# A change to a kernel

A Trainium2 kernel in Tile for eight cores. Each change is traced through the code before it is run; then its result is given, and at the end why.

## The inputs

From the reference program:

~~~python
kernel_name = 'mk_vit_tower_d1_tok_img256_e98e00'
~~~

The reference program's inputs, by name, type and shape, before any split over the cores:

~~~text
x: bfloat16 [4, 64, 512, 64]
L0_tok_W: bfloat16 [256, 1152]
L0_attn_Wq: bfloat16 [256, 256]
L0_attn_bq: bfloat16 [256]
L0_attn_Wk: bfloat16 [256, 256]
L0_attn_bk: bfloat16 [256]
L0_attn_Wv: bfloat16 [256, 256]
L0_attn_bv: bfloat16 [256]
L0_attn_decay: bfloat16 [256]
L0_attn_ln1_g: bfloat16 [256]
L0_attn_ln1_b: bfloat16 [256]
L0_attn_W1: bfloat16 [1024, 256]
L0_attn_b1: bfloat16 [1024]
L0_attn_W2: bfloat16 [256, 1024]
L0_attn_b2: bfloat16 [256]
L0_attn_ln2_g: bfloat16 [256]
L0_attn_ln2_b: bfloat16 [256]
L0_ffn_router_w: bfloat16 [8, 256]
L0_ffn_w1: bfloat16 [8, 256, 256]
L0_ffn_b1: bfloat16 [8, 256]
L0_ffn_w2: bfloat16 [8, 256, 256]
L0_ffn_b2: bfloat16 [8, 256]
~~~

## The kernel

This version passes the check below. Parts that the changes do not touch are left out, as marked.

~~~python
import ml_dtypes
import numpy as np
import concourse.bass as bass
from concourse import mybir
from concourse.libnrt import PhysicalAddress
from concourse.replica_groups import get_dma_mask_from_physical, logical_to_physical_core_id
BF = mybir.dt.bfloat16
F32 = mybir.dt.float32
ACTF = mybir.ActivationFunctionType
ALU = mybir.AluOpType
ENG = mybir.EngineType
GROUPS = [list(range(8))]
EPS = 1e-5
NCH = 4
EVEN = [("r", 0), ("r", 2), ("r", 4), ("r", 6), ("r", 8), ("i", 2), ("i", 4), ("i", 6)]
ODD = [("r", 1), ("r", 3), ("r", 5), ("r", 7), ("i", 1), ("i", 3), ("i", 5), ("i", 7)]
def input_shard_spec():
    return {"x": (("core_a", "core_b"), None, None, "hbm")}
def _table():
    items = EVEN + ODD
    co = np.zeros((2, 64, 8, 4, 2), np.float32)
    for ch in range(8):
        for a in range(2):
            kind, f = items[2 * ch + a]
            for r in range(4):
                for h in range(2):
                    th = 2 * np.pi * f * (h * 4 + r) / 16
                    co[a, :, ch, r, h] = (np.cos(th) if kind == "r" else -np.sin(th)) / 4
    return np.concatenate([np.eye(128, dtype=np.float32), co.reshape(128, 64)], 1).astype(ml_dtypes.bfloat16)
def _route(arm, src, dst):
    base = arm.logical - arm.logical % 8
    node = arm.pa.node_id
    a = logical_to_physical_core_id(base + src, node)
    b = logical_to_physical_core_id(base + dst, node)
    pa = PhysicalAddress.from_phys(b)
    return dict(pid=pa.pnc, routing_id=pa.rid, dma_engine_mask=get_dma_mask_from_physical(a, b))
def _incs(arm, src, dst):
    return bin(_route(arm, src, dst)["dma_engine_mask"]).count("1")
class Sched:
    LAT = 150.0
    def __init__(self, tags):
        self.ops, self.last_w, self.readers, self.users, self.tag_of = [], {}, {}, {}, {}
        self.tags = tags
        self.bonus = 0.0
    def add(self, eng, dur=None, emit=None, r=(), w=(), alloc=None, post=0.0):
        k = len(self.ops)
        alloc = [] if alloc is None else [alloc] if not isinstance(alloc, list) else alloc
        for key, tag in alloc:
            self.tag_of[key] = tag
            w = list(w) + [key]
        preds = set()
        for key in r:
            preds.update(self.last_w.get(key, ()))
            if key in self.tag_of:
                self.users.setdefault(key, []).append(k)
            self.readers.setdefault(key, []).append(k)
        for key in w:
            preds.update(self.last_w.get(key, ()))
            preds.update(self.readers.get(key, ()))
            if key in self.tag_of:
                self.users.setdefault(key, []).append(k)
            self.last_w[key] = [k]
            self.readers[key] = []
        preds.discard(k)
        alts = [(eng, dur, emit)] if isinstance(eng, str) else eng
        self.ops.append(dict(alts=alts, dur=min(a[1] for a in alts), preds=preds, alloc=alloc, post=post, bonus=self.bonus))
    def run(self, t0=0.0, free0=None, win={}, fill=None):
        ops = self.ops
        n = len(ops)
        succ = [[] for _ in range(n)]
        for k, o in enumerate(ops):
            for p in o["preds"]:
                succ[p].append(k)
        prio = [0.0] * n
        for k in range(n - 1, -1, -1):
# ... lines 76 to 80 left out
        free = dict(free0 or {})
# ... lines 82 to 89 left out
        while avail:
# ... lines 91 to 93 left out
            for k in avail:
                o = ops[k]
                full = [t for _, t in o["alloc"] if not slots[t]]
                for t in full:
                    held[t] = max(held.get(t, -1e18), prio[k] + o["bonus"])
# ... lines 99 to 115 left out
            for key in uses[k]:
                left[key] -= 1
                rel[key] = max(rel[key], f + o["post"] + self.LAT)
                if left[key] == 0:
                    slots[self.tag_of[key]].append(rel[key])
            avail.discard(k)
            out.append((s, k, alt))
            for x in succ[k]:
                same = all(a[0] == eng for a in ops[x]["alts"])
                lat = (60.0 if eng != "PE" else 0.0) if same else self.LAT
                ready[x] = max(ready[x], f + o["post"] + lat)
                npred[x] -= 1
# ... lines 128 to 131 left out
        out.sort(key=lambda a: (a[0], a[1]))
        if fill:
            emit, until = fill
            pe = [a for a in out if a[2][0] == "PE"]
            for a, b in zip(pe, pe[1:]):
                t = a[0] + a[2][1]
                for q in range(int((b[0] - t) * 0.6 / 300.0) if t < until else 0):
                    out.append((t + 1.0 + q, n, ("PE", 300.0, emit)))
            out.sort(key=lambda a: (a[0], a[1]))
        for _, _, alt in out:
            alt[2]()
        return free
def kernel(tc, ins, outs):
    nc = tc.nc
    out = outs[0]
    x = ins["x"]
    pe, act, dve, pool, sp = nc.tensor, nc.scalar, nc.vector, nc.gpsimd, nc.sync
    import contextlib
    with contextlib.ExitStack() as es:
        const = es.enter_context(tc.sbuf_pool(name="const", bufs=1))
        small = es.enter_context(tc.sbuf_pool(name="small", bufs=4))
        QA = (0,)
        PS = {"mm": 2, "tr": 2, "tk": 2, "mo": 2}
        psum_cm = contextlib.ExitStack()
        psp = {t: psum_cm.enter_context(tc.psum_pool(name="psa_" + t, bufs=b)) for t, b in PS.items()}
        dram = es.enter_context(tc.tile_pool(name="dram", bufs=2, space=bass.MemoryType.DRAM))
        every = [dram.tile([4, 7, 32, 256 * n], BF, name="every%d" % u, bufs=1) for u, n in enumerate((4, 4, 4, 1, 1, 1, 1))]
        early_cm = tc.sbuf_pool(name="early", bufs=1)
        early = early_cm.__enter__()
        def etile(shape, dt, name, **kw):
            return early.tile(shape, dt, name=name, **kw)
        def ctile(shape, dt, name):
            return const.tile(shape, dt, name=name)
        T = {}
        def ps(key, tag, shape, dt):
            T[key] = psp[tag].tile(shape, dt, name="p_" + tag, tag=tag)
            return T[key]
        tab = ctile([128, 192], BF, "tab")
        tab_d = nc.inline_tensor(_table(), name="own_tab")
        sp.dma_start(out=tab[:], in_=tab_d[:, :])
        ident = tab[:, 0:128]
        wtok = etile([128, 2, 1152], BF, "wtok")
        for a in range(2):
            (act, sp)[a].dma_start(out=wtok[:, a], in_=ins["L0_tok_W"][a * 128:(a + 1) * 128, :])
        xst = etile([128, 64, 4, 32], BF, "xst")
        xs = etile([128, 4, 4, 17, 32], BF, "xs")
        xv = x[0].rearrange("c (m h r) v -> h c m (r v)", h=2, r=4)
        vrow = etile([48, 128], BF, "vrow")
        vecs = [("decay", "L0_attn_decay", 2), ("g1", "L0_attn_ln1_g", 2), ("be1", "L0_attn_ln1_b", 2),
                ("bk", "L0_attn_bk", 2), ("bv", "L0_attn_bv", 2), ("bq", "L0_attn_bq", 2),
# ... lines 182 to 186 left out
        for nm, key, n in vecs:
            vcol[nm] = row
            src = ins[key]
            src = (src.rearrange("e f -> (e f)") if len(src.shape) == 2 else src).rearrange("(a p) -> a p", p=128)
            vdma.append((row, n, src))
            row += n
        NE = vcol["b1"]
        NV = row
        vrow2 = ctile([24, 128], BF, "vrow2")
        wnat = {}
        for q in range(4):
# ... lines 198 to 201 left out
            if q < 3:
                nm = ("Wk", "Wv", "Wq")[q]
                wnat[nm] = etile([128, 2, 256], BF, nm + "n")
                sp.dma_start(out=wnat[nm][:], in_=ins["L0_attn_" + nm].rearrange("(a p) k -> p a k", p=128))
        xe = ctile([128, 32], BF, "xe")
# ... lines 207 to 209 left out
        sp.dma_start(out=rwn[:], in_=ins["L0_ffn_router_w"][:, :])
        for lo, n, src in vdma[8:]:
            sp.dma_start(out=vrow2[lo - NE:lo - NE + n, :], in_=src)
        w1n = ctile([128, 8, 256], BF, "w1n")
        sp.dma_start(out=w1n[:], in_=ins["L0_attn_W1"].rearrange("(a p) k -> p a k", p=128))
# ... lines 215 to 222 left out
        sp.dma_start(out=ew1[:], in_=ins["L0_ffn_w1"].rearrange("e (a p) k -> p e a k", p=128))
        sp.dma_start(out=ew2[:], in_=ins["L0_ffn_w2"].rearrange("e (a p) k -> p e a k", p=128))
        hq = ctile([128, NCH, 4, 256], BF, "hq")
        rho = ctile([128, NCH, 4], F32, "rho")
        su1 = ctile([128, NCH, 4], F32, "su1")
        mu0 = ctile([128, NCH, 4], F32, "mu0")
        qd = ctile([128, 2, 2048], BF, "qd")
        rl = ctile([128, 2, 2048], BF, "rl")
        cprev = ctile([128, 2, 32], F32, "cprev")
        w1T = ctile([128, 16, 128], BF, "w1T")
        w2T = ctile([128, 16, 128], BF, "w2T")
        rwT = ctile([128, 2, 8], BF, "rwT")
        vec = ctile([128, 48], F32, "vec")
        mhalf = ctile([128, 8], F32, "mhalf")
        hT = ctile([128, 2, 2048], BF, "hT")
        mem = ctile([128, 2, NCH, 512], F32, "mem")
        wqkv = {nm: ctile([128, 4, 128], BF, nm + "T") for nm in ("Wk", "Wv", "Wq")}
        dlo = ctile([128, 2, 64], F32, "dlo")
        dhi = ctile([128, 2, 33], F32, "dhi")
        dec = etile([128, 2, 512], F32, "dec")
        zrow = etile([128, 64], F32, "zrow")
        wp = etile([128, 2, 16, 64], BF, "wp")
        wT = etile([128, 8, 256], BF, "wT")
        kmat = etile([128, 64, 64], BF, "kmat")
        weff = etile([128, 4, 2, 256], BF, "weff")
        cl = ctile([128, 2, 33], F32, "cl")
        c0t = ctile([128, 6, 512], BF, "c0t")
        csend = ctile([128, 2], F32, "csend")
        crecv = ctile([128, 2], F32, "crecv")
        def V(nm, i):
            return vec[:, vcol[nm] + i:vcol[nm] + i + 1]
        def chunk_of(t, m, j):
            return t[:, m, j * 512:(j + 1) * 512]
        def seg(t, m, j):
            return chunk_of(t, m, j).rearrange("p (v nl i) -> p i nl v", nl=4, i=4)
        def n4(ap):
            return ap.rearrange("p (i nl v) -> p i nl v", i=4, nl=4)
        S = Sched(dict(PS, kT=4, kv=4, vT=3, q=3))
        X_AT = {0: 17600.0, 1: 21000.0, 2: 24400.0, 3: 27500.0}
        def arrive(key, t):
            S.add("dma_" + key, t, lambda: None, w=[key])
        arrive("tab", 2300.0)
        arrive("W", 4200.0)
        for q in range(4):
# ... lines 267 to 271 left out
        SCAN = (("DVE", dve, 1116.0),)
        def c_misc():
            dve.memset(mhalf[:], -0.5)
            dve.memset(zrow[:], 0.0)
            dve.memset(dhi[:, :, 0:1], 1.0)
            dve.memset(cl[:, :, 0:1], 0.0)
        S.add("DVE", 500.0, c_misc, w=["misc"])
        def mk_kmat(lo, hi, e):
            idx = tab[:, 0:64]
            e.tensor_tensor(out=kmat[:, lo:hi], in0=tab[:, 128 + lo:128 + hi].unsqueeze(2).to_broadcast([128, hi - lo, 64]),
                            in1=fold[:].unsqueeze(1).to_broadcast([128, hi - lo, 64]), op=ALU.mult)
        fold = etile([128, 64], BF, "fold")
        S.add("DVE", 100.0, lambda: dve.tensor_add(fold[:], tab[:, 0:64], tab[:, 64:128]), r=["tab"], w=["fold"])
        for g in range(8):
            S.add([("DVE", 600.0, lambda g=g: mk_kmat(g * 8, (g + 1) * 8, dve)),
                   ("Pool", 960.0, lambda g=g: mk_kmat(g * 8, (g + 1) * 8, pool))], r=["tab", "fold"], w=["kmat%d" % g])
        def f():
            for lo, n, src in vdma[:8]:
                pool.dma_start(out=vrow[lo:lo + n, :], in_=src)
        S.add("Pool", 4200.0, f, r=["kmat%d" % q for q in range(8)], w=["vrow"], post=5500.0)
        wv = wtok[:].rearrange("p a (k c) -> p a k c", c=64)
        def mk_wp(par, cp):
            for a in range(2):
                if par == 0:
                    cp(wp[:, a, 0:5], wv[:, a, 0:9:2])
                    cp(wp[:, a, 5:8], wv[:, a, 11:16:2])
                else:
                    cp(wp[:, a, 8:12], wv[:, a, 1:8:2])
                    cp(wp[:, a, 12:16], wv[:, a, 10:17:2])
        for par in range(2):
            S.add([("DVE", 810.0, lambda par=par: mk_wp(par, dve.tensor_copy)), ("ACT", 1300.0, lambda par=par: mk_wp(par, act.copy))],
                  r=["W"], w=["wp%d" % par])
        warm = etile([128, 512], BF, "warm")
        dve.memset(warm[:], 0.0)
        def f():
            p = ps("warm", "mm", [128, 512], F32)
            for _ in range(9):
                pe.matmul(p[:], lhsT=warm[:, 0:128], rhs=warm[:], start=True, stop=True)
        S.add("PE", 3900.0, f, alloc=("warm", "mm"))
        def bias_evac(eng, o, i, b):
            if eng == "ACT":
                act.activation(o, i, ACTF.Identity, bias=b)
            else:
                dve.tensor_scalar(o, i, b, None, op0=ALU.add)
        def evac(eng, o, i):
            (act.copy if eng == "ACT" else dve.tensor_copy)(o, i)
        def tr4(name, dst, blocks, rkeys, wkey):
            n = len(blocks)
            def f(name=name):
                pt = ps(name, "tr", [128, n, 128], BF)
                for k, b in enumerate(blocks):
                    pe.transpose(pt[:, k], b, ident)
            S.add("PE", 70.0 * n, f, r=rkeys, alloc=(name, "tr"))
            S.add([(e, d, lambda e=e: evac(e, dst, T[name][:, 0:n].rearrange("p a b -> p (a b)")))
                   for e, d in (("ACT", 51.0 + 107.0 * n), ("DVE", 64.0 + 67.0 * n))], r=[name], w=[wkey])
        for c2 in range(4):
            bl = []
            for k in range(2):
                ch = c2 * 2 + k
                for a in range(2):
                    bl.append(wp[:, a, 2 * ch:2 * ch + 2].rearrange("p t c -> p (t c)"))
            tr4("wtr%d" % c2, wT[:, c2 * 2:c2 * 2 + 2].rearrange("p a b -> p (a b)"), bl, ["tab", "wp%d" % (c2 // 2)], "wT%d" % c2)
        sA = {}
        for rp in range(2):
            for par in range(2):
                def f(rp=rp, par=par):
                    p = ps(("we", rp, par), "mm", [128, 2, 256], F32)
                    for k in range(2):
                        for c in range(4):
                            ch = par * 4 + c
                            r = rp * 2 + k
                            pe.matmul(p[:, k], lhsT=kmat[:, (ch * 4 + r) * 2:(ch * 4 + r) * 2 + 2].rearrange("p h c -> p (h c)"),
                                      rhs=wT[:, ch], start=c == 0, stop=c == 3)
                S.add("PE", 1400.0, f, r=["wT%d" % (2 * par), "wT%d" % (2 * par + 1)] + ["kmat%d" % (4 * par + q) for q in range(4)],
                      alloc=(("we", rp, par), "mm"))
            def g(rp=rp):
                sA[rp] = etile([128, 2, 256], F32, "sA%d" % rp)
                act.copy(sA[rp][:], T["we", rp, 0][:])
            S.add("ACT", 478.0, g, r=[("we", rp, 0)], w=["sA%d" % rp])
            for s in range(2):
                S.add("DVE", 663.0, lambda rp=rp, s=s: (dve.tensor_add if s == 0 else dve.tensor_sub)(
                    weff[:, rp * 2:rp * 2 + 2, s], sA[rp][:], T["we", rp, 1][:]),
                    r=["sA%d" % rp, ("we", rp, 1)], w=["weff%d%d" % (rp, s)])
        WEFF = ["weff%d%d" % (a, b) for a in range(2) for b in range(2)]
        S.add("PE", 70.0, lambda: pe.transpose(ps("vtr", "tr", [128, 48], BF)[:, 0:NE], vrow[0:NE, :], tab[0:NE, 0:NE]),
              r=["vrow", "tab"], alloc=("vtr", "tr"))
        S.add("DVE", 120.0, lambda: dve.tensor_copy(vec[:, 0:NE], T["vtr"][:, 0:NE]), r=["vtr"], w=["vec"])
        def mk_dec():
            for m in range(2):
                dve.tensor_copy(dec[:, m], V("decay", m).to_broadcast([128, 512]))
                dve.memset(dec[:, m].rearrange("p (v n) -> p v n", n=16)[:, :, 0:1], 0.0)
        S.add("DVE", 1000.0, mk_dec, r=["vec"], w=["dec"])
        def mk_pow():
            for m in range(2):
                dve.tensor_tensor_scan(dlo[:, m], V("decay", m).to_broadcast([128, 64]), zrow[:], 1.0, op0=ALU.mult, op1=ALU.add)
            for m in range(2):
                dve.tensor_tensor_scan(dhi[:, m, 1:33], dlo[:, m, 63:64].to_broadcast([128, 32]), zrow[:, 0:32], 1.0,
                                       op0=ALU.mult, op1=ALU.add)
        S.add("DVE", 900.0, mk_pow, r=["vec", "misc"], w=["dpow"])
        for nm in ("Wk", "Wv", "Wq"):
            tr4(nm + "tr", wqkv[nm][:].rearrange("p a b -> p (a b)"),
                [wnat[nm][:, m, k * 128:(k + 1) * 128] for k in range(2) for m in range(2)], [nm], nm + "T")
        for j in range(NCH):
            for i in range(4):
                S.add([(nm, d, lambda i=i, j=j, e=e: e.tensor_copy(
                    xs[:, :, i, 4 * j:4 * j + 4], xst[:, 16 * j + i:16 * j + i + 13:4].rearrange("p m r v -> p r m v")))
                    for nm, e, d in (("DVE", dve, 202.0), ("Pool", pool, 550.0))], r=["x%d" % j], w=[("xs", j, i)])
        S.add("DVE", 150.0, lambda: dve.tensor_copy(xs[:, :, 0, 16], xe[:].unsqueeze(1).to_broadcast([128, 4, 32])),
              r=["late"], w=[("xs", 4, 0)])
        def proj(nm, m, j, key, extra=()):
            def f():
                p = ps(key, "mm", [128, 512], F32)
                for k in range(2):
                    pe.matmul(p[:], lhsT=wqkv[nm][:, k * 2 + m], rhs=(seg if nm == "Wq" else chunk_of)(hT, k, j),
                              start=k == 0, stop=k == 1)
            S.add("PE", 535.0, f, r=[nm + "T", ("hT", j, 0), ("hT", j, 1)], alloc=[(key, "mm")] + list(extra))
        def query(j):
            for m in range(2):
                qk = ("qp", j, m)
                proj("Wq", m, j, qk, [(("q", j, m), "q")])
                def mk_q(e, m, j, qk):
                    T["q", j, m] = small.tile([128, 512], BF, name="q", tag="q", bufs=3)[:]
                    bias_evac(e, T["q", j, m], T[qk][:], V("bq", m))
                S.add([(e, d, lambda j=j, m=m, qk=qk, e=e: mk_q(e, m, j, qk))
                       for e, d in (("ACT", 571.0), ("DVE", 663.0))], r=[qk, "vec"], w=[("q", j, m)])
                S.add([(nm, d, lambda j=j, m=m, e=e: e.tensor_tensor(
                    out=n4(chunk_of(qd, m, j)), in0=n4(T["q", j, m]),
                    in1=dlo[:, m, 16 * j:16 * j + 16].rearrange("p (nl i) -> p i nl", i=4).unsqueeze(3).to_broadcast([128, 4, 4, 32]),
                    op=ALU.mult)) for nm, e, d in (("Pool", pool, 995.0),)], r=[("q", j, m), "dpow"], w=[("qd", j, m)])
                S.add([(nm, d, lambda j=j, m=m, e=e: e.tensor_tensor(
                    out=n4(chunk_of(rl, m, j)), in0=mem[:, m, j].rearrange("p (v nl i) -> p i nl v", nl=4, i=4),
                    in1=n4(T["q", j, m]), op=ALU.mult)) for nm, e, d in (("DVE", dve, 602.0), ("Pool", pool, 1342.0))],
                    r=[("q", j, m), ("mem", j, m)], w=[("rl", j, m)])
        def q0(m, z):
            def f(e):
                e.tensor_tensor(out=c0t[:, 2 * z + m].rearrange("p (a v) -> p a v", v=32),
                                in0=chunk_of(qd, m, 0).rearrange("p (a v) -> p a v", v=32),
                                in1=(cl, dhi)[z][:, m, 0:32].unsqueeze(1).to_broadcast([128, 16, 32]), op=ALU.mult)
            S.add([("Pool", 1107.0, lambda: f(pool)), ("DVE", 602.0, lambda: f(dve))],
                  r=[("qd", 0, m), "dpow"], w=[("q0", z, m)])
        def hr(i):
            return c0t[:, 4 + i // 2, (i % 2) * 256:(i % 2) * 256 + 256]
        for j in range(NCH):
            S.bonus = -1000.0 * j
            def mkst(j=j):
                for nm, w in (("st", 24), ("mv", 8), ("uv", 8), ("rr", 8), ("nmu", 4)):
                    T[nm, j] = small.tile([128, w], F32, name=nm, tag=nm)
            for ip in range(2):
                key = ("ph", j, ip)
                need = [("xs", j, i) for i in range(4)] + ([("xs", j + 1, 0)] if ip else [])
                def f(j=j, ip=ip, key=key):
                    p = ps(key, ("tk", "mo")[ip], [128, 2, 256], F32)
                    for k in range(2):
                        n_mm = 0
                        for s in range(2):
                            i = ip * 2 + k + s
                            lo = 4 * j + (1 if i == 4 else 0)
                            for r in range(4):
                                lhsT = xs[:, r, i % 4, lo:lo + 4].rearrange("p n v -> p (n v)")
                                pe.matmul(p[:, k], lhsT=lhsT, rhs=weff[:, r, s], start=n_mm == 0, stop=n_mm == 7)
                                n_mm += 1
                S.add("PE", 16 * 135.0, f, r=WEFF + need, alloc=(key, ("tk", "mo")[ip]))
                def f(j=j, ip=ip, key=key):
                    if ip == 0:
                        mkst(j)
                    for k in range(2):
                        i = ip * 2 + k
                        dve.bn_stats(T["st", j][:, i * 6:i * 6 + 6], T[key][:, k])
                    for k in range(2):
                        i = ip * 2 + k
                        dve.bn_aggr(T["mv", j][:, 2 * i:2 * i + 2], T["st", j][:, i * 6:i * 6 + 6])
                S.add("DVE", 960.0, f, r=[key], w=[("mv", j, ip)])
            def f(j=j):
                mv = T["mv", j][:].rearrange("p (i t) -> p i t", t=2)
                dve.tensor_scalar(T["uv", j][:, 0:4], mv[:, :, 1], 1.0 + EPS, EPS * EPS, op0=ALU.mult, op1=ALU.add)
                dve.tensor_scalar(T["uv", j][:, 4:8], mv[:, :, 1], EPS, None, op0=ALU.add)
            S.add("DVE", 142.0, f, r=[("mv", j, 0), ("mv", j, 1)], w=[("uv", j)])
            for h in range(2):
                S.add("Pool", 983.0, lambda j=j, h=h: pool.tensor_tensor(
                    out=T["rr", j][:, 4 * h:4 * h + 4], in0=T["uv", j][:, 4 * h:4 * h + 4], in1=mhalf[:, 0:4], op=ALU.pow),
                    r=[("uv", j), "misc"], w=[(("rr", "rs")[h], j)])
            S.add("DVE", 80.0, lambda j=j: dve.scalar_tensor_tensor(
                T["nmu", j][:], T["mv", j][:].rearrange("p (i t) -> p i t", t=2)[:, :, 0], -1.0, T["rr", j][:, 0:4],
                op0=ALU.mult, op1=ALU.mult), r=[("rr", j), ("mv", j, 0)], w=[("nmu", j)])
            for i in range(4):
                S.add([("ACT", 451.0, lambda j=j, i=i: act.activation(
                    hq[:, j, i], T["ph", j, i // 2][:, i % 2], ACTF.Identity, bias=T["nmu", j][:, i:i + 1],
                    scale=T["rr", j][:, i:i + 1])),
                    ("DVE", 396.0, lambda j=j, i=i: dve.tensor_scalar(
                        hq[:, j, i], T["ph", j, i // 2][:, i % 2], T["rr", j][:, i:i + 1], T["nmu", j][:, i:i + 1],
                        op0=ALU.mult, op1=ALU.add))], r=[("nmu", j), ("ph", j, i // 2)], w=[("hq", j, i)])
            def f(j=j):
                pool.tensor_copy(mu0[:, j], T["mv", j][:].rearrange("p (i t) -> p i t", t=2)[:, :, 0])
                pool.tensor_mul(su1[:, j], T["uv", j][:, 0:4], T["rr", j][:, 0:4])
                pool.tensor_mul(rho[:, j], su1[:, j], T["rr", j][:, 4:8])
            S.add("Pool", 400.0, f, r=[("rr", j), ("rs", j), ("mv", j, 0), ("nmu", j)], w=[("fx", j)])
            for m in range(2):
                key = ("ht", j, m)
                def f(j=j, m=m, key=key):
                    p = ps(key, "tr", [128, 4, 128], BF)
                    for i in range(4):
                        pe.transpose(p[:, i], hq[:, j, i, m * 128:(m + 1) * 128], ident)
                S.add("PE", 280.0, f, r=[("hq", j, i) for i in range(4)], alloc=(key, "tr"))
                S.add([("ACT", 664.0, lambda j=j, m=m, key=key: act.activation(
                    seg(hT, m, j), T[key][:].rearrange("p i (nl v) -> p i nl v", nl=4), ACTF.Identity, bias=V("be1", m),
                    scale=V("g1", m))),
                    ("DVE", 663.0, lambda j=j, m=m, key=key: dve.tensor_scalar(
                        seg(hT, m, j), T[key][:].rearrange("p i (nl v) -> p i nl v", nl=4), V("g1", m), V("be1", m),
                        op0=ALU.mult, op1=ALU.add))], r=[key, "vec"], w=[("hT", j, m)])
            for m in range(2):
                kk, kp, vp, kvk = ("kT", j, m), ("kp", j, m), ("vp", j, m), ("kv", j, m)
                proj("Wk", m, j, kp, [(kk, "kT"), (kvk, "kv")])
                def f(e, kk=kk, kp=kp, m=m):
                    T[kk] = early.tile([128, 512], BF, name="kT", tag="kT", bufs=4)
                    bias_evac(e, T[kk][:], T[kp][:], V("bk", m))
# ... lines 487 to 489 left out
                def f(e, vk=vk, vp=vp, m=m):
                    T[vk] = early.tile([128, 512], BF, name="vT", tag="vT", bufs=3)
                    bias_evac(e, T[vk][:], T[vp][:], V("bv", m))
                S.add("ACT", 571.0, lambda f=f: f("ACT"), r=[vp, "vec"], alloc=(vk, "vT"))
                def f(e, kk=kk, vk=vk, kvk=kvk):
                    T[kvk] = early.tile([128, 512], BF, name="kv", tag="kv", bufs=4)
                    e.tensor_tensor(out=T[kvk][:], in0=T[vk][:], in1=T[kk][:], op=ALU.mult)
                S.add("Pool", 1000.0, lambda f=f: f(pool), r=[vk, kk], w=[kvk])
                if j > 0:
                    def f(kvk=kvk, m=m, j=j):
                        first = T[kvk][:].rearrange("p (v n) -> p v n", n=16)[:, :, 0]
                        prev = mem[:, m, j - 1].rearrange("p (v n) -> p v n", n=16)[:, :, 15]
                        dve.scalar_tensor_tensor(first, prev, V("decay", m), first, op0=ALU.mult, op1=ALU.add)
# ... lines 503 to 509 left out
        S.bonus = -20000.0
        for m in range(2):
            q0(m, 1)
        for i in range(4):
            S.add([("ACT", 400.0, lambda i=i: act.activation(hr(i), hq[:, 0, i], ACTF.Copy, scale=rho[:, 0, i:i + 1])),
                   ("DVE", 165.0, lambda i=i: dve.tensor_scalar(hr(i), hq[:, 0, i], rho[:, 0, i:i + 1], None, op0=ALU.mult))],
                  r=[("fx", 0), ("hq", 0, i)], w=[("hr", i)])
        S.bonus = 0.0
        for m in range(2):
            S.add("DVE", 110.0, lambda m=m: dve.tensor_tensor_scan(
                cl[:, m, 1:33], dlo[:, m, 63:64].to_broadcast([128, 32]),
                mem[:, m, 3].rearrange("p (v n) -> p v n", n=16)[:, :, 15], 0.0, op0=ALU.mult, op1=ALU.add),
                r=[("mem", 3, m), "dpow", "misc"], w=[("cl", m)])
        S.add("DVE", 70.0, lambda: dve.tensor_copy(csend[:], cl[:, :, 32]), r=[("cl", 0), ("cl", 1)], w=["csend"])
        def f():
            for arm in tc.SwitchCoreId([ENG.Pool], n=256):
                r = arm.logical % 8
                if r % 2 == 0:
                    oc.remote_dma(crecv[:], csend[:], remote_sem=oc.sems[7], **_route(arm, r, r + 1))
                else:
                    oc.wait_entry_barrier(synchronizes=[])
                    oc.wait_inc(oc.sems[7], _incs(arm, r - 1, r), acquire=[crecv[:]])
        S.add("Pool", 450.0, f, r=["csend", "misc"], w=["sent"])
        def qdc(j, m, e):
            o = chunk_of(qd, m, j).rearrange("p (a v) -> p a v", v=32)
            e.tensor_tensor(out=o, in0=o, in1=cprev[:, m].unsqueeze(1).to_broadcast([128, 16, 32]), op=ALU.mult)
# ... lines 536 to 539 left out
        free = S.run()
        early_cm.__exit__(None, None, None)
        psum_cm.close()
        PS = {"mm": 3, "tr": 1, "tk": 2, "mo": 2}
        for t, b in PS.items():
            psp[t] = es.enter_context(tc.psum_pool(name="psb_" + t, bufs=b))
        LT = dict(xt=2, xx=2, h2=2, h2T=2, g1T=2, h1=2, mt=2, acc=2, mT=3, cwB=2, gT=8, ob=4)
        late = es.enter_context(tc.sbuf_pool(name="late", bufs=2, reuse_waits="tile"))
        WIN = {"Pool": 800.0, "DVE": 840.0, "ACT": 420.0, "PE": 60.0}
        B1 = (1424.0, -6919.0, -9609.0, -15729.0)
        B2 = (-2420.0, -5122.0, -24070.0, -26936.0)
        S = Sched(dict(PS, q=3, **LT))
        def lt(key, shape, dt, bufs=None):
            T[key] = late.tile(shape, dt, name=key[0], tag=key[0], bufs=bufs or LT[key[0]])
            return T[key]
        def stats_op(key, mvk, src, rk, ip):
            def f():
                if ip == 0:
                    T[mvk] = small.tile([128, 4, 2], F32, name="bmv", tag="bmv")
                    T[mvk, "s"] = small.tile([128, 4, 6], F32, name="bst", tag="bst")
                for i in (2 * ip, 2 * ip + 1):
                    dve.bn_stats(T[mvk, "s"][:, i], src(i))
                for i in (2 * ip, 2 * ip + 1):
                    dve.bn_aggr(T[mvk][:, i], T[mvk, "s"][:, i])
            S.add("DVE", 850.0, f, r=rk, w=[(mvk, ip)])
        def rstd_ops(mvk, rkey):
            def f():
                T[rkey, "v"] = small.tile([128, 4], F32, name="bve", tag="bve")
                dve.tensor_scalar(T[rkey, "v"][:], T[mvk][:, :, 1], EPS, None, op0=ALU.add)
            S.add("DVE", 71.0, f, r=[(mvk, 0), (mvk, 1)], w=[(rkey, "v")])
            def f():
                T[rkey] = small.tile([128, 4], F32, name="brs", tag="brs")
                pool.tensor_tensor(out=T[rkey][:], in0=T[rkey, "v"][:], in1=mhalf[:, 0:4], op=ALU.pow)
            S.add("Pool", 983.0, f, r=[(rkey, "v")], w=[rkey])
        PARTS = {0: [(0, 4)], 1: [(0, 4)], 2: [(0, 4)], 3: [(0, 1), (1, 2), (2, 3), (3, 4)]}
        n_parts = [0]
        def moe(j):
            MT = [("mT", j), ("mT", j, 0), ("mT", j, 1)]
# ... lines 578 to 581 left out
                def f(key=key, tiles=tiles, tag=tag):
                    p = ps(key, tag, [128, 2, 256], F32)
                    for k2, i in enumerate(tiles):
                        pe.matmul(p[:, k2], lhsT=T["cT", j][:, i * 128:(i + 1) * 128], rhs=eb2[:], start=k2 == 0, stop=False)
                S.add("PE", 135.0 * len(tiles), f, r=[("cT", j)] + ([("omo", j)] if b else []),
                      w=["omoc"] + ([] if b else [("omo", j)]), alloc=(key, tag))
# ... lines 588 to 591 left out
                    def f(e=e, fb=fb, key=key):
                        p = ps(key, "mm", [128, 512], F32)
                        for k in range(2):
                            pe.matmul(p[:], lhsT=ew1[:, e, k, fb * 128:(fb + 1) * 128], rhs=T["mT", j][:, k],
                                      start=k == 0, stop=k == 1)
                    S.add("PE", 535.0, f, r=MT + ([("oe", j, e)] if fb else []), w=[] if fb else [("oe", j, e), "oec"],
                          alloc=[(key, "mm")] + ([(gk, "gT")] if fb == 0 else []))
                    def f(e=e, fb=fb, key=key, gk=gk):
                        if fb == 0:
                            lt(gk, [128, 2, 512], BF)
                        act.activation(T[gk][:, fb], T[key][:], ACTF.Gelu, bias=V("eb1", e * 2 + fb))
                    S.add("ACT", 571.0, f, r=[key] + ([gk] if fb else []), w=[(gk, 1)] if fb else [(gk, 0), gk])
                    S.add("DVE", 335.0, lambda e=e, fb=fb, gk=gk: dve.tensor_mul(
                        T[gk][:, fb], T[gk][:, fb], T["cwB", j][:, e]), r=[("cwB", j), gk], w=[(gk, fb)])
            def e2(e, b):
                gk = ("gT", j, e)
                def f():
                    p = T["mo", j, b]
                    for k2, i in enumerate(banks[b]):
                        for k in range(2):
                            pe.matmul(p[:, k2], lhsT=T[gk][:, k, i * 128:(i + 1) * 128], rhs=ew2[:, e, k],
                                      start=False, stop=e == 7 and k == 1 and i == banks[b][-1])
                S.add("PE", 270.0 * len(banks[b]), f, r=[gk, (gk, 0), (gk, 1)], w=[("mo", j, b)])
# ... lines 615 to 618 left out
            for lo, hi in PARTS[j]:
# ... lines 620 to 628 left out
                for b in mine:
                    t0, t1 = banks[b][0], banks[b][-1] + 1
                    def f(b=b, t0=t0, t1=t1, lo=lo, u=u):
                        if t0 == lo:
                            lt(("ob", u), [128, 4, 256], BF)
                        dve.tensor_add(T["ob", u][:, t0 - lo:t1 - lo], T["mo", j, b][:, 0:t1 - t0], T["acc", j][:, t0:t1])
                    if t0 == lo:
                        S.add("DVE", 130.0 + 267.0 * (t1 - t0), f, r=[("mo", j, b), ("acc", j)], w=[("ob", u, 0)],
                              alloc=(("ob", u), "ob"))
                    else:
                        S.add("DVE", 130.0 + 267.0 * (t1 - t0), f, r=[("mo", j, b), ("acc", j), ("ob", u, 0)], w=[("ob", u, 1)])
                def f(lo=lo, hi=hi, n=n, u=u):
                    ob = T["ob", u][:, 0:n].rearrange("p a b -> p (a b)")
                    dst = out[:, :, :].flatten().rearrange("(rv c nl f) -> c nl rv f", rv=256, c=NCH, nl=4)[j]
                    dst = dst[:, :, lo * 256:hi * 256]
                    (act if split else sp).dma_start(out=dst[:, 0:32], in_=ob)
                    for arm in tc.SwitchCoreId([ENG.Pool, ENG.SP], n=256):
                        r = arm.logical % 8
                        if r:
                            oc.remote_dma(every[u][:, r - 1], ob, remote_sem=oc.sems[u], **_route(arm, r, 0))
                            continue
                        oc.wait_entry_barrier(synchronizes=[])
                        oc.wait_inc(oc.sems[u], sum(_incs(arm, q, 0) for q in range(1, 8)), acquire=[every[u][:]])
                        sp.dma_start(out=dst[:, 32:256], in_=every[u][:].rearrange("nl r v f -> nl (r v) f"))
# ... lines 653 to 655 left out
        for b0 in range(0, 16, 8):
            bl = [w1n[:, m, k * 128:(k + 1) * 128] for k in range(2) for m in range(8)][b0:b0 + 8]
            tr4("w1tr%d" % b0, w1T[:, b0:b0 + 8].rearrange("p a b -> p (a b)"), bl, [], "w1T%d" % b0)
            bl = [w2n[:, m, k * 128:(k + 1) * 128] for k in range(8) for m in range(2)][b0:b0 + 8]
            tr4("w2tr%d" % b0, w2T[:, b0:b0 + 8].rearrange("p a b -> p (a b)"), bl, [], "w2T%d" % b0)
        S.add("PE", 70.0, lambda: pe.transpose(ps("vtr2", "tr", [128, 48], BF)[:, 0:NV - NE], vrow2[:], tab[0:NV - NE, 0:NV - NE]),
              alloc=("vtr2", "tr"))
        S.add("DVE", 80.0, lambda: dve.tensor_copy(vec[:, NE:NV], T["vtr2"][:, 0:NV - NE]), r=["vtr2"], w=["vec2"])
        def f():
            p = ps("prw", "tr", [128, 2, 8], BF)
            for k in range(2):
                pe.transpose(p[:, k], rwn[:, k * 128:(k + 1) * 128], tab[0:8, 0:8])
        S.add("PE", 100.0, f, r=[], alloc=("prw", "tr"))
        S.add("DVE", 80.0, lambda: dve.tensor_copy(rwT[:], T["prw"][:]), r=["prw"], w=["rwT"])
        S.add("COLL", 4000.0, lambda: None, w=["crecv"])
        spare = psp["mo"].tile([128, 512], F32, name="p_mo", tag="mo")
        def idle_mm():
            pe.matmul(spare[:], lhsT=ident, rhs=hq[:, 0, 0:2].rearrange("p a b -> p (a b)"), start=True, stop=True)
        def f():
            for m in range(2):
                dve.scalar_tensor_tensor(cprev[:, m], dhi[:, m, 0:32], crecv[:, m:m + 1], cl[:, m, 0:32], op0=ALU.mult, op1=ALU.add)
        S.add("DVE", 200.0, f, r=["crecv"], w=["cprev"])
        for j in range(NCH):
            K = lambda nm, j=j: (nm, j)
            S.bonus = B1[j]
            if j not in QA:
                query(j)
            def f(e, j=j):
                t = lt(("xx", j), [128, 4, 256], F32)
                for i in range(4):
                    if e is act:
                        act.activation(t[:, i], hq[:, j, i], ACTF.Identity, bias=mu0[:, j, i:i + 1], scale=su1[:, j, i:i + 1])
                    else:
                        e.tensor_scalar(t[:, i], hq[:, j, i], su1[:, j, i:i + 1], mu0[:, j, i:i + 1], op0=ALU.mult, op1=ALU.add)
            S.add([("Pool", 2110.0, lambda f=f: f(pool)), ("DVE", 1330.0, lambda f=f: f(dve)), ("ACT", 1600.0, lambda f=f: f(act))],
                  alloc=(K("xx"), "xx"))
            def f(e, j=j):
                e.tensor_tensor(out=T["xx", j][:], in0=T["xx", j][:], in1=b2B[:].unsqueeze(1).to_broadcast([128, 4, 256]), op=ALU.add)
            S.add([("Pool", 2071.0, lambda f=f: f(pool)), ("DVE", 1135.0, lambda f=f: f(dve))], w=[K("xx")])
            if j == 0:
                for m in range(2):
                    q0(m, 0)
                dg = small.tile([128, 2, 128], BF, name="dg", tag="dg", bufs=1)
                for m in range(2):
                    S.add("DVE", 130.0, lambda m=m: dve.tensor_scalar(dg[:, m], ident, crecv[:, m:m + 1], None, op0=ALU.mult),
                          r=["crecv"], w=[("dg", m)])
                for ip in range(2):
                    key = ("px", 0, ip)
                    def f(ip=ip, key=key):
                        p = ps(key, "tk", [128, 2, 256], F32)
                        for k in range(2):
                            i = 2 * ip + k
                            pe.matmul(p[:, k], lhsT=ident, rhs=hr(i), start=k == 0, stop=False)
                            for m in range(2):
                                o = p[:, k, m * 128:(m + 1) * 128]
                                pe.matmul(o, lhsT=rl[:, m, i * 128:(i + 1) * 128], rhs=ident, start=False, stop=False)
                                pe.matmul(o, lhsT=c0t[:, m, i * 128:(i + 1) * 128], rhs=ident, start=False, stop=False)
                    S.add("PE", 830.0, f, r=[("q0", 0, 0), ("q0", 0, 1), ("rl", 0, 0), ("rl", 0, 1)] + [("hr", i) for i in range(4)]
                          + ([("opx", 0)] if ip else []), w=[] if ip else [("opx", 0)], alloc=[(key, "tk")] + ([(K("xt"), "xt")] if ip == 0 else []))
                    def f(ip=ip, key=key):
                        p = T[key]
                        for k in range(2):
                            i = 2 * ip + k
                            for m in range(2):
                                pe.matmul(p[:, k, m * 128:(m + 1) * 128], lhsT=c0t[:, 2 + m, i * 128:(i + 1) * 128], rhs=dg[:, m],
                                          start=False, stop=k == 1 and m == 1)
                    S.add("PE", 280.0, f, r=[("q0", 1, 0), ("q0", 1, 1), ("dg", 0), ("dg", 1)], w=[key])
                    stats_op(None, ("mv2", j), lambda i: T["px", 0, i // 2][:, i % 2], [key], ip)
                    def f(ip=ip, key=key):
                        if ip == 0:
                            lt(("xt", 0), [128, 4, 256], BF)
                        act.copy(T["xt", 0][:, 2 * ip:2 * ip + 2], T[key][:])
                    if ip == 0:
                        S.add("ACT", 478.0, f, r=[key], w=[("xt", 0, 0), K("xt")])
                    else:
                        S.add("ACT", 478.0, f, r=[key, ("xt", 0, 0)], w=[("xt", 0, 1)])
            else:
                for m in range(2):
                    S.add([("Pool", 1107.0, lambda j=j, m=m: qdc(j, m, pool)), ("DVE", 602.0, lambda j=j, m=m: qdc(j, m, dve))],
                          r=["cprev"], w=[("qd", j, m)])
                for ip in range(2):
                    key = ("px", j, ip)
                    def f(j=j, ip=ip, key=key):
                        p = ps(key, "tk", [128, 2, 256], F32)
                        for k in range(2):
                            lo = j * 512 + (ip * 2 + k) * 128
                            for m in range(2):
                                o = p[:, k, m * 128:(m + 1) * 128]
                                pe.matmul(o, lhsT=rl[:, m, lo:lo + 128], rhs=ident, start=True, stop=False)
                                pe.matmul(o, lhsT=qd[:, m, lo:lo + 128], rhs=ident, start=False, stop=True)
                    S.add("PE", 560.0, f, r=[("qd", j, 0), ("qd", j, 1), ("rl", j, 0), ("rl", j, 1), ("opx", j)][:4 + ip], w=[("opx", j)] if ip == 0 else [],
                          alloc=[(key, "tk")] + ([(K("xt"), "xt")] if ip == 0 else []))
                    def f(j=j, ip=ip, key=key):
                        if ip == 0:
                            lt(("xt", j), [128, 4, 256], BF)
                        for k in range(2):
                            i = ip * 2 + k
                            dve.scalar_tensor_tensor(T["xt", j][:, i], hq[:, j, i], rho[:, j, i:i + 1], T[key][:, k],
                                                     op0=ALU.mult, op1=ALU.add)
                    if ip == 0:
                        S.add("DVE", 800.0, f, r=[key], w=[("xt", j, 0), K("xt")])
                    else:
                        S.add("DVE", 800.0, f, r=[key, ("xt", j, 0)], w=[("xt", j, 1)])
                    stats_op(None, ("mv2", j), lambda i, j=j: T["xt", j][:, i], [("xt", j, ip), ("xt", j)], ip)
            rstd_ops(("mv2", j), ("r2", j))
            def f(e, j=j):
                e.tensor_tensor(out=T["xx", j][:], in0=T["xx", j][:], in1=T["xt", j][:], op=ALU.add)
            S.add([("Pool", 2071.0, lambda f=f: f(pool)), ("DVE", 1135.0, lambda f=f: f(dve))], r=[K("xt"), ("xt", j, 0), ("xt", j, 1)], w=[K("xx")])
            def f(j=j):
                h2 = lt(("h2", j), [128, 4, 256], BF)
                mv = T["mv2", j]
                for i in range(4):
                    dve.tensor_scalar(h2[:, i], T["xt", j][:, i], mv[:, i, 0:1], T["r2", j][:, i:i + 1],
                                      op0=ALU.subtract, op1=ALU.mult)
            S.add("DVE", 660.0, f, r=[("r2", j), K("xt"), (("mv2", j), 0), (("mv2", j), 1)], alloc=(K("h2"), "h2"))
            def feat(srck, dstk, j=j, g=None):
                key = (dstk, "p", j)
                def f():
                    p = ps(key, "tr", [128, 2, 4, 128], BF)
                    for m in range(2):
                        for i in range(4):
                            pe.transpose(p[:, m, i], T[srck, j][:, i, m * 128:(m + 1) * 128], ident)
                S.add("PE", 560.0, f, r=[(srck, j)], alloc=[(key, "tr"), ((dstk, j), dstk)])
                if g is None:
                    def f():
                        lt((dstk, j), [128, 2, 512], BF)
                        act.copy(T[dstk, j][:].rearrange("p a b -> p (a b)"), T[key][:].rearrange("p m a b -> p (m a b)"))
                    S.add("ACT", 905.0, f, r=[key], w=[(dstk, j, 0), (dstk, j, 1), (dstk, j)])
                    return
                for m in range(2):
                    def f(m=m):
                        if m == 0:
                            lt((dstk, j), [128, 2, 512], BF)
                        act.activation(T[dstk, j][:, m], T[key][:, m].rearrange("p a b -> p (a b)"), ACTF.Identity,
                                       bias=V(g[1], m), scale=V(g[0], m))
                    S.add("ACT", 571.0, f, r=[key] + ([(dstk, j, 0)] if m else []), w=[(dstk, j, 1)] if m else [(dstk, j, 0), (dstk, j)])
            feat("h2", "h2T", g=("g2", "be2"))
            H2 = [K("h2T"), ("h2T", j, 0), ("h2T", j, 1)]
            for fb in range(8):
                key = ("m1", j, fb)
                def f(j=j, fb=fb, key=key):
                    p = ps(key, "mm", [128, 512], F32)
                    for k in range(2):
                        pe.matmul(p[:], lhsT=w1T[:, k * 8 + fb], rhs=T["h2T", j][:, k], start=k == 0, stop=k == 1)
                S.add("PE", 535.0, f, r=H2 + ["w1T%d" % q for q in range(0, 16, 8)] + ([("om1", j)] if fb else []), w=[] if fb else [("om1", j)], alloc=[(key, "mm")] + ([(K("g1T"), "g1T")] if fb == 0 else []))
                def f(j=j, fb=fb, key=key):
                    if fb == 0:
                        lt(("g1T", j), [128, 8, 512], BF)
                    act.activation(T["g1T", j][:, fb], T[key][:], ACTF.Relu, bias=V("b1", fb))
                if fb == 0:
                    S.add("ACT", 571.0, f, r=[key, "vec2"], w=[("g1T", j, 0), K("g1T")])
                else:
                    S.add("ACT", 571.0, f, r=[key, ("g1T", j, 0)], w=[("g1T", j, fb)])
            for ip in range(2):
                key = ("m2", j, ip)
                for k2 in range(2):
                    def f(j=j, ip=ip, k2=k2, key=key):
                        if k2 == 0:
                            ps(key, "tk", [128, 2, 256], F32)
                        p = T[key]
                        i = ip * 2 + k2
                        for k in range(8):
                            pe.matmul(p[:, k2], lhsT=T["g1T", j][:, k, i * 128:(i + 1) * 128],
                                      rhs=w2T[:, 2 * k:2 * k + 2].rearrange("p a b -> p (a b)"), start=k == 0, stop=k == 7)
                    rk = [("g1T", j, q) for q in range(8)] + [K("g1T")] + ["w2T%d" % q for q in range(0, 16, 8)]
                    if k2 == 0:
                        S.add("PE", 1080.0, f, r=rk + ([("om2", j)] if ip else []), w=[] if ip else [("om2", j)], alloc=[(key, "tk")] + ([(K("h1"), "h1")] if ip == 0 else []))
                    else:
                        S.add("PE", 1080.0, f, r=rk, w=[key])
                def f(j=j, ip=ip, key=key):
                    if ip == 0:
                        lt(("h1", j), [128, 4, 256], F32)
                    dve.tensor_add(T["h1", j][:, ip * 2:ip * 2 + 2], T[key][:], T["xx", j][:, ip * 2:ip * 2 + 2])
# ... lines 829 to 834 left out
            def f(j=j):
                mt = lt(("mt", j), [128, 4, 256], BF)
                mv = T["mv3", j]
                for i in range(4):
                    dve.tensor_scalar(mt[:, i], T["h1", j][:, i], mv[:, i, 0:1], T["r3", j][:, i:i + 1],
                                      op0=ALU.subtract, op1=ALU.mult)
            S.add("DVE", 800.0, f, r=[("r3", j), K("h1"), ("h1", j, 0), ("h1", j, 1), (("mv3", j), 0), (("mv3", j), 1)],
                  alloc=(K("mt"), "mt"))
            def f(j=j):
                a = lt(("acc", j), [128, 4, 256], F32)
                pool.tensor_tensor(out=a[:], in0=T["h1", j][:], in1=T["mt", j][:], op=ALU.add)
            S.add("Pool", 2071.0, f, r=[K("mt"), K("h1")], alloc=(K("acc"), "acc"))
            feat("mt", "mT")
            MT = [K("mT"), ("mT", j, 0), ("mT", j, 1)]
            def f(j=j):
                p = ps(("pl", j), "tr", [128, 4, 8], F32)
                for i in range(4):
                    for k in range(2):
                        pe.matmul(p[:, i], lhsT=T["mT", j][:, k, i * 128:(i + 1) * 128], rhs=rwT[:, k], start=k == 0, stop=k == 1)
            S.add("PE", 520.0, f, r=MT + ["rwT"], alloc=(("pl", j), "tr"))
            def f(j=j):
                for nm in ("lg", "top", "ex", "th", "cw"):
                    T[nm] = small.tile([128, 4, 8], F32, name=nm, tag=nm)
                T["rt", j] = {nm: T[nm] for nm in ("lg", "top", "ex", "th", "cw")}
                R = T["rt", j]
                dve.tensor_copy(R["lg"][:], T["pl", j][:])
                for i in range(4):
                    dve.max(R["top"][:, i], R["lg"][:, i])
                dve.tensor_tensor(out=R["ex"][:], in0=R["lg"][:], in1=R["top"][:, :, 0:1].to_broadcast([128, 4, 8]), op=ALU.subtract)
# ... lines 864 to 866 left out
            def f(j=j):
                R = T["rt", j]
                lg, top, ex, th, cw = (R[k] for k in ("lg", "top", "ex", "th", "cw"))
                dve.tensor_tensor(out=cw[:], in0=lg[:], in1=top[:, :, 1:2].to_broadcast([128, 4, 8]), op=ALU.is_ge)
            S.add("DVE", 102.0, f, r=[("ex", j)], w=[("cw0", j)])
            def f(j=j):
                R = T["rt", j]
                lg, top, ex, th, cw = (R[k] for k in ("lg", "top", "ex", "th", "cw"))
                dve.tensor_scalar(ex[:], th[:], 1.0, None, op0=ALU.add)
                dve.reciprocal(ex[:], ex[:])
                dve.tensor_scalar(th[:], th[:], -1.0, 1.0, op0=ALU.mult, op1=ALU.add)
                dve.tensor_mul(ex[:], ex[:], th[:])
                S1 = small.tile([128, 4], F32, name="S", tag="S")
                S2 = small.tile([128, 4], F32, name="S2", tag="S2")
                dve.reduce_sum(S1[:], ex[:], axis=mybir.AxisListType.X)
                dve.tensor_mul(cw[:], cw[:], ex[:])
                dve.reduce_sum(S2[:], cw[:], axis=mybir.AxisListType.X)
                dve.scalar_tensor_tensor(S2[:], S1[:], 1e-12, S2[:], op0=ALU.mult, op1=ALU.max)
                dve.reciprocal(S2[:], S2[:])
                R["cwb"] = small.tile([128, 4, 8], BF, name="cwb", tag="cwb")
                dve.tensor_tensor(out=R["cwb"][:], in0=cw[:], in1=S2[:].unsqueeze(2).to_broadcast([128, 4, 8]), op=ALU.mult)
            S.add("DVE", 1700.0, f, r=[("th", j), ("cw0", j)], w=[("cwb", j)])
            def f(j=j):
                p = ps(("pcT", j), "tr", [8, 4, 128], BF)
                for i in range(4):
                    pe.transpose(p[:, i], T["rt", j]["cwb"][:, i], ident)
            S.add("PE", 280.0, f, r=[("cwb", j)], alloc=(("pcT", j), "tr"))
            def f(j=j):
                T["cT", j] = small.tile([8, 512], BF, name="cT", tag="cT")
                act.copy(T["cT", j][:], T["pcT", j][:].rearrange("p a b -> p (a b)"))
            S.add("ACT", 478.0, f, r=[("pcT", j)], w=[("cT", j)])
            def f(j=j):
                d = dram.tile([8, 512], BF, name="cTd", tag="cTd")
                act.dma_start(out=d[:], in_=T["cT", j][:])
                b = lt(("cwB", j), [128, 8, 512], BF)
                sp.dma_start(out=b[:].rearrange("p e t -> p (e t)"),
                             in_=d[:].rearrange("e t -> (e t)").unsqueeze(0).to_broadcast([128, 4096]))
# ... lines 904 to 906 left out
        S.run(t0=min(free["DVE"], free["PE"]), free0=dict(free, COLL=free["DVE"] + 100.0), win=WIN, fill=(idle_mm, 90000.0))
        order.__exit__(None, None, None)
~~~

## The check

Each version is built for the chip and then run in the instruction-level simulator with its race detector on. The run must end, and the outputs must be finite and agree with the reference within bounds. A version can fail by a data race, a semaphore race, a deadlock, NaN or inf, wrong values, a read of memory that it has not written, or a refusal by the build. The simulator fills memory that was never written with NaN and refuses most reads of bytes that still belong to an earlier tile. Tile gives a tile its slot at its first write; tiles of one tag take their slots in the order in which the code first writes them, while other ready work may be reordered; a deadlock over slots is found when the kernel is built.

## Change 1, to the kernel above

~~~diff
--- before.py
+++ after.py
@@ -14,6 +14,7 @@
 NCH = 4
 EVEN = [("r", 0), ("r", 2), ("r", 4), ("r", 6), ("r", 8), ("i", 2), ("i", 4), ("i", 6)]
 ODD = [("r", 1), ("r", 3), ("r", 5), ("r", 7), ("i", 1), ("i", 3), ("i", 5), ("i", 7)]
+PAIRS = [tuple(f if kind == "r" else 9 + f for kind, f in (EVEN + ODD)[2 * ch:2 * ch + 2]) for ch in range(8)]
 def input_shard_spec():
     return {"x": (("core_a", "core_b"), None, None, "hbm")}
 def _table():
@@ -241,7 +242,6 @@
         dhi = ctile([128, 2, 33], F32, "dhi")
         dec = etile([128, 2, 512], F32, "dec")
         zrow = etile([128, 64], F32, "zrow")
-        wp = etile([128, 2, 16, 64], BF, "wp")
         wT = etile([128, 8, 256], BF, "wT")
         kmat = etile([128, 64, 64], BF, "kmat")
         weff = etile([128, 4, 2, 256], BF, "weff")
@@ -290,17 +290,6 @@
                 pool.dma_start(out=vrow[lo:lo + n, :], in_=src)
         S.add("Pool", 4200.0, f, r=["kmat%d" % q for q in range(8)], w=["vrow"], post=5500.0)
         wv = wtok[:].rearrange("p a (k c) -> p a k c", c=64)
-        def mk_wp(par, cp):
-            for a in range(2):
-                if par == 0:
-                    cp(wp[:, a, 0:5], wv[:, a, 0:9:2])
-                    cp(wp[:, a, 5:8], wv[:, a, 11:16:2])
-                else:
-                    cp(wp[:, a, 8:12], wv[:, a, 1:8:2])
-                    cp(wp[:, a, 12:16], wv[:, a, 10:17:2])
-        for par in range(2):
-            S.add([("DVE", 810.0, lambda par=par: mk_wp(par, dve.tensor_copy)), ("ACT", 1300.0, lambda par=par: mk_wp(par, act.copy))],
-                  r=["W"], w=["wp%d" % par])
         warm = etile([128, 512], BF, "warm")
         dve.memset(warm[:], 0.0)
         def f():
@@ -328,9 +317,10 @@
             bl = []
             for k in range(2):
                 ch = c2 * 2 + k
+                (k0, k1) = PAIRS[ch]
                 for a in range(2):
-                    bl.append(wp[:, a, 2 * ch:2 * ch + 2].rearrange("p t c -> p (t c)"))
-            tr4("wtr%d" % c2, wT[:, c2 * 2:c2 * 2 + 2].rearrange("p a b -> p (a b)"), bl, ["tab", "wp%d" % (c2 // 2)], "wT%d" % c2)
+                    bl.append(wv[:, a, k0:k1 + 1:k1 - k0])
+            tr4("wtr%d" % c2, wT[:, c2 * 2:c2 * 2 + 2].rearrange("p a b -> p (a b)"), bl, ["tab", "W"], "wT%d" % c2)
         sA = {}
         for rp in range(2):
             for par in range(2):
@@ -422,14 +412,12 @@
                 def f(j=j, ip=ip, key=key):
                     p = ps(key, ("tk", "mo")[ip], [128, 2, 256], F32)
                     for k in range(2):
-                        n_mm = 0
-                        for s in range(2):
+                        for n_mm in range(8):
+                            s, r = n_mm // 2 % 2, n_mm // 4 * 2 + n_mm % 2
                             i = ip * 2 + k + s
                             lo = 4 * j + (1 if i == 4 else 0)
-                            for r in range(4):
-                                lhsT = xs[:, r, i % 4, lo:lo + 4].rearrange("p n v -> p (n v)")
-                                pe.matmul(p[:, k], lhsT=lhsT, rhs=weff[:, r, s], start=n_mm == 0, stop=n_mm == 7)
-                                n_mm += 1
+                            lhsT = xs[:, r, i % 4, lo:lo + 4].rearrange("p n v -> p (n v)")
+                            pe.matmul(p[:, k], lhsT=lhsT, rhs=weff[:, r, s], start=n_mm == 0, stop=n_mm == 7)
                 S.add("PE", 16 * 135.0, f, r=WEFF + need, alloc=(key, ("tk", "mo")[ip]))
                 def f(j=j, ip=ip, key=key):
                     if ip == 0:
~~~

### Trace

**Step 1. Hunks in the diff's order.**
- Module level: adds `PAIRS`, eight pairs of integers.
- Tiles: removes `wp` (bf16 `[128, 2, 16, 64]`, 4096 bytes per partition) from `early`.
- Removes `mk_wp` and its two `S.add` calls, along with keys `wp0` and `wp1`.
- wtr loop: transpose inputs become `wv[:, a, k0:k1 + 1:k1 - k0]`; the read keys become `["tab", "W"]`. PSUM tag `tr` and `wT` are still written.
- Token matmul loop: the eight accumulation terms are reordered; tags `tk`/`mo`, inputs `xs` and `weff`.

**Step 2. Values of `PAIRS`.** An "r" item gives f and an "i" item gives 9 + f.
- ch0: (r0, r2) = (0, 2). ch1: (4, 6). ch2: (r8, i2) = (8, 11). ch3: (i4, i6) = (13, 15).
- ch4: (1, 3). ch5: (5, 7). ch6: (i1, i3) = (10, 12). ch7: (14, 16).

The removed copies put `wv[:, a, 0:9:2]` = 0, 2, 4, 6, 8 in slots 0..4, `11:16:2` = 11, 13, 15 in slots 5..7, `1:8:2` = 1, 3, 5, 7 in slots 8..11 and `10:17:2` = 10, 12, 14, 16 in slots 12..15. Slots 2ch and 2ch+1 then give (0,2), (4,6), (8,11), (13,15), (1,3), (5,7), (10,12), (14,16). All eight match. The comprehension reads module globals `EVEN` and `ODD`, which are defined above it.

**Step 3. Do the slices select exactly two rows?** For ch0, `0:3:2` gives 0, 2. For ch2, `8:12:3` gives 8, 11, with 14 out of range. For ch7, `14:17:2` gives 14, 16. `wtok` has 1152 / 64 = 18 rows per `a`, so the largest index 16 is inside. Each slice has shape `[128, 2, 64]`, 128 elements per partition, ordered (t, c) as `p t c -> p (t c)` was. The transposed output has partition t*64 + c, the same as before, so `wT[:, ch]` keeps its contents and its agreement with `_table`, whose `co` puts `a` on the partition halves.

**Step 4. Is a transpose input with a split free dimension legal?** The old operand folded to one contiguous run. The new one has dims [row, 128], [128 elements, 2], [1, 64], or a 192-element step for ch2. Such rows cannot be folded by a rearrange. The partition is still dim 0 with a step of one row, and the later steps stay inside the 2304-element row: for a = 1, ch7 the last element is 1152 + 16*64 + 63 = 2239. The Trainium skill says in its SBUF page that an operand is a start address and step/count pairs in a 4-D layout, with partitions from dim 0 alone. Three dims satisfy that.

Could the builder want a two-dimensional input? The printed code already gives the matmul a multi-dimensional moving operand against a flat output: `rhs=(seg if nm == "Wq" else chunk_of)(hT, k, j)` has shape `[128, 4, 4, 32]` while `p[:]` is `[128, 512]`. That shows operands counted by elements there. No printed transpose or stationary operand has a split free dim, so this does not prove that `pe.transpose` has no stricter shape check. The Trainium skill does not say that it has one. This remains the one open point.

Fast weight load splits 128 columns into four chunks of 32 with one step between chunks. Here the chunks start at 0, 32, 128 and 160 (ch0), which is not uniform. The skill describes that as a choice made by code generation and bounds only the column step; no rule on a two-run weight is stated. It is kept as a small risk, not a finding.

**Step 5. Dtypes and the transpose output.** `wtok` is bf16, `ident` is bf16 and `pt` is bf16 `[128, 4, 128]`, 1024 bytes, inside one bank. Each `pt[:, k]` is unit step with an even count, starting at a multiple of 256 bytes, the aligned case the PSUM page requires for two-byte transposes. Nothing changed on the output side.

**Step 6. Who writes the bytes now read by TensorE?** `(act, sp)[a].dma_start(out=wtok[:, a], ...)` writes both halves before the Sched emission in program order. Both are tracked tile writes, so Tile orders the transposes after them. In the Sched model, `"W"` is written by an arrival with `arrive("W", 4200.0)`, and `"tab"` by another; both keys exist before the wtr ops are added. With `wp0`/`wp1` gone, does another reader remain? The only printed uses were the tr4 call and the removed block. `wv` itself stays defined before the loop.

**Step 7. Lifetime of `wtok`.** It was last read by DVE or ACT; now it is last read by PE transposes. It lives in `early`, which closes after `S.run()`, and the late pool reuses that space with `reuse_waits="tile"`. Tile's releases depend on all accessors, and the transposes are accessors. Removing `wp` only shrinks the pool.

**Step 8. Token loop by hand.** `s, r = n_mm // 2 % 2, n_mm // 4 * 2 + n_mm % 2`:
- n 0: (0,0); 1: (0,1); 2: (1,0); 3: (1,1); 4: (0,2); 5: (0,3); 6: (1,2); 7: (1,3).

Every (s, r) pair appears once. The old loop covered the same set. `i = ip * 2 + k + s` and `lo` are recomputed each trip: for ip=1, k=1, s=1, i = 4, giving `xs[:, r, 0, 4*j + 1 : 4*j + 5]`; j=3 gives 13:17, inside the 17 slots. The last slot at j=3 comes from the tail key `("xs", 4, 0)`, covered by `need`. For r of 1..3 slot 16 matters too: `xs[:, :, 0, 16]` writes all r.

**Step 9. PSUM flags.** `start` is on n_mm 0 and `stop` on 7. Group k=0 completes its eight matmuls before k=1's `start` clears the bank's bits. The cleared bits do not erase k=0's data, and nothing accumulates to k=0 afterwards. Only fp32 summation order differs, far below bf16 bounds. `WEFF` is still required in full by the op.

**Step 10. Does the shifted schedule endanger slots?** The four wtr ops still take `(name, "tr")`, with one evacuation each as reader. In `run`, a slot returns only when `left[key] == 0`, at a time after the reader's finish, so emission order keeps at most two live `tr` tiles whatever the new times. Parts of `run` are left out; the printed release lines support this. Closures: `bl` is built eagerly, so `k0`, `k1` are not captured late. No semaphore or remote DMA line changed.

**Step 11. Weighing.** Index mapping, accumulation set, ordering and lifetimes all come out equivalent. The riskiest new access is the strided two-run `wv` slice as a transpose input. Its ordering is closed by the `wtok` DMA lines, its layout by the unchanged (t, c) order. What is left is a possible build refusal of the three-dim operand, which no stated rule supports. The forecast is that the version passes.

Verdict before the run: it passes the check (chance of passing: 82 in 100).

### Result

The version was refused by the build.

~~~text
AssertionError: matmul: the stationary operand (lhsT) lowers to [[2304, 128], [128, 2], [1, 64]], which must be a [K, M] pattern with exactly one free dimension (got 3 dims including the partition dim); slice or rearrange lhsT so its free dims merge (the compiler back end: "RHS AP can only have one free dimension")
~~~

## Trying a fix

The transpose takes its data block as lhsT, which may have only one free dimension. The change passes `wv[:, a, k0:k1 + 1:k1 - k0]`. A row of `wtok` holds 2 * 1152 = 2304 elements, and PAIRS[0] = (0, 2) steps 2 * 64 = 128, giving the message's [[2304, 128], [128, 2], [1, 64]]. No pair is adjacent, so all 16 blocks have this slip; the copy into `wp` used to make them contiguous. Step 4 left this open and leaned on a moving operand. The repair can supply 128 adjacent columns per block without those copies. The load can place each pair so, leaving one full transpose per block; splitting the transposes would need outputs from partition 64. The printed `kmat` and `xs` stationary operands merge.

~~~diff
--- before.py
+++ after.py
@@ -172,7 +172,10 @@
         sp.dma_start(out=tab[:], in_=tab_d[:, :])
         ident = tab[:, 0:128]
-        wtok = etile([128, 2, 1152], BF, "wtok")
-        for a in range(2):
-            (act, sp)[a].dma_start(out=wtok[:, a], in_=ins["L0_tok_W"][a * 128:(a + 1) * 128, :])
+        wtok = etile([128, 2, 1024], BF, "wtok")
+        tsrc = ins["L0_tok_W"].rearrange("(a p) (k c) -> a p k c", p=128, c=64)
+        for ch, (k0, k1) in enumerate(PAIRS):
+            for a in range(2):
+                (act, sp)[a].dma_start(out=wtok[:, a, ch * 128:(ch + 1) * 128].rearrange("p (t c) -> p t c", c=64),
+                                       in_=tsrc[a, :, k0:k1 + 1:k1 - k0])
         xst = etile([128, 64, 4, 32], BF, "xst")
         xs = etile([128, 4, 4, 17, 32], BF, "xs")
@@ -290,5 +293,4 @@
                 pool.dma_start(out=vrow[lo:lo + n, :], in_=src)
         S.add("Pool", 4200.0, f, r=["kmat%d" % q for q in range(8)], w=["vrow"], post=5500.0)
-        wv = wtok[:].rearrange("p a (k c) -> p a k c", c=64)
         warm = etile([128, 512], BF, "warm")
         dve.memset(warm[:], 0.0)
@@ -318,7 +320,6 @@
             for k in range(2):
                 ch = c2 * 2 + k
-                (k0, k1) = PAIRS[ch]
                 for a in range(2):
-                    bl.append(wv[:, a, k0:k1 + 1:k1 - k0])
+                    bl.append(wtok[:, a, ch * 128:(ch + 1) * 128])
             tr4("wtr%d" % c2, wT[:, c2 * 2:c2 * 2 + 2].rearrange("p a b -> p (a b)"), bl, ["tab", "W"], "wT%d" % c2)
         sA = {}
~~~

Each block becomes one run of 128 elements, so its stationary pattern has one free dimension, and the (t, c) order that `kmat` expects is kept. Sixteen disjoint DMAs fill 8 * 128 = 1024 columns per half, and each transpose waits for its own DMA. The tile shrinks by 512 bytes per partition. Remaining risks are the stepped DRAM slice, a left-out use of `wtok` or `wv`, and a later build fault hidden so far; the reordered sums are complete. A pass is likely. Chance of passing: 88 in 100.

The patched version passed the check.

The run confirms that `wtok` can be loaded in pair order and transposed without the copies; it was not run on a chip. The patch cures the fault: the stationary operand itself changes. It gives up the two whole-row loads for sixteen smaller ones, and leaves the `arrive("W", 4200.0)` estimate as it was. No left-out use of `wtok` or `wv` stopped the build. The reordered token sums passed together with the rest.

## Why change 1 failed

The rule that decides comes from the message: the compiler back end takes a stationary operand as a `[K, M]` pattern with one free dimension. Here the inner dim is [1, 64], so the two free dims merge only when the outer step equals the inner run of 64, and that would need a row step of one. Before the change, `mk_wp` set the rows of each pair side by side, so `rearrange("p t c -> p (t c)")` folded them.

On a chip. The build refuses this version, so no program exists and nothing reaches a chip.

The trace in hindsight. Step 4 went wrong. It asked the right question, whether a split free dimension is legal, but tested it on the wrong operand: `rhs=(seg if nm == "Wq" else chunk_of)(hT, k, j)` is the moving side. It let the general limit on operand dims stand for a stationary operand too. It then noted that "No printed transpose or stationary operand has a split free dim", but left this as an open point instead of counting it against the change.

The printed code gave the sign. Stationary operands over several dims are folded to one run, as in `lhsT = xs[:, r, i % 4, lo:lo + 4].rearrange("p n v -> p (n v)")` and the `kmat` operand with `"p h c -> p (h c)"`. Step 4 itself saw that the new rows "cannot be folded by a rearrange".

Step 11 weighed the remaining doubt as slight, and its forecast of a pass was wrong. The lowered dims that step 4 wrote out match the message, and the counts in steps 2, 3 and 8 hold. The patched version keeps the pair order of step 2 and moves it into the load.

To carry over. When a change drops a gather copy and feeds a strided slice to a transpose or as `lhsT`, write out its lowered [step, count] pairs and check that the free dims merge into one; a multi-dim `rhs` elsewhere proves nothing for the stationary side.
